# A change to a kernel

A Trainium2 kernel in raw Bass. Each change is traced through the code before it is run; then its result is given, and at the end why.

## The inputs

From the reference program:

~~~python
kernel_name = 'mk_flamingo_gated_d2_seqx_r8_b98d10'
~~~

The reference program's inputs, by name, type and shape:

~~~text
x: float32 [32, 128, 128]
ctx_1024: float32 [32, 128, 128]
g_xattn: float32 [2]
g_ffn: float32 [2]
L0_xattn_Wq: float32 [128, 128]
L0_xattn_bq: float32 [128]
L0_xattn_Wk: float32 [128, 128]
L0_xattn_bk: float32 [128]
L0_xattn_Wv: float32 [128, 128]
L0_xattn_bv: float32 [128]
L0_xattn_Wo: float32 [128, 128]
L0_xattn_bo: float32 [128]
L0_ffn_ln_scale: float32 [128]
L0_ffn_ln_bias: float32 [128]
L0_ffn_attn_w: float32 [128, 128]
L0_ffn_attn_b: float32 [128]
L0_ffn_gate_w: float32 [8, 128]
L0_ffn_w1: float32 [8, 128, 512]
L0_ffn_b1: float32 [8, 512]
L0_ffn_w2: float32 [8, 512, 128]
L0_ffn_b2: float32 [8, 128]
L0_ffn_next_w: float32 [128, 128]
L0_ffn_next_b: float32 [128]
L1_xattn_Wq: float32 [128, 1024]
L1_xattn_Wk: float32 [128, 1024]
L1_xattn_Wv: float32 [128, 1024]
L1_xattn_Wo: float32 [1024, 128]
L1_xattn_bo: float32 [128]
L1_ffn_router_w: float32 [8, 128]
L1_ffn_gate_w: float32 [8, 352, 128]
L1_ffn_up_w: float32 [8, 352, 128]
L1_ffn_down_w: float32 [8, 128, 352]
~~~

## The kernel

This version passes the check below. Parts that the changes do not touch are left out, as marked.

~~~python
from contextlib import ExitStack
import numpy as np
import concourse.bass as bass
from concourse import mybir
ALU = mybir.AluOpType
ACT = mybir.ActivationFunctionType
F32 = mybir.dt.float32
F16 = mybir.dt.float16
BF16 = mybir.dt.bfloat16
AX = mybir.AxisListType
P = 128
B = 32
PAIRS = B // 2
H = 16
D0 = P // H
G = 32
HD1 = 64
E = 8
H0 = 4
I1 = 352
# ... lines 21 to 26 stand in the diff
    for n, (lhsT, rhs) in enumerate(pairs):
        last = nc.tensor.matmul(out, lhsT, rhs, start=start and n == 0, stop=stop and n == len(pairs) - 1,
                                skip_group_check=True)
    return last
class Setup:
    pass
# ... lines 33 to 51 stand in the diff
    k.attn_wT = sb("attn_wT", [P, P])
    k.next_wT = sb("next_wT", [P, P])
    k.ffn_cols = sb("ffn_cols", [P, 4])
# ... lines 55 to 68 left out
    k.rows_cleared = ctx.enter_context(nc.semaphore("rows_cleared"))
    k.x_landed = ctx.enter_context(nc.semaphore("x_landed"))
    k.ffn0_landed = ctx.enter_context(nc.semaphore("ffn0_landed"))
    with ExitStack() as tmp:
        def tb(name, shape, dt=F32):
            return tmp.enter_context(nc.sbuf_tensor(name, shape, dt))
# ... lines 75 to 81 stand in the diff
        numbers = tb("numbers", [P, B], mybir.dt.int32)
        empty_row = tb("empty_row", [P, ROW])
        router = tb("router", [E, P])
        router_c = tb("router_c", [E, P])
        router_bn = tb("router_bn", [E, 8])
        gu = tb("gu", [P, 2, 3, E, P])
        down = k.cT[:, :, :, :].rearrange("p a b n -> p (a b n)").bitcast(F32)[:, 0:E * I1].rearrange("p (e i) -> p e i", e=E)
# ... lines 89 to 101 stand in the diff
        for w in range(3):
            for q in range(2):
                jobs.append(("t", big_landed, [(big[:, w, (4 * q + n) * P:(4 * q + n + 1) * P], P, P) for n in range(4)],
                             ("copy", bigT[:, w, 4 * q:4 * q + 4, :].rearrange("p a n -> p (a n)"))))
        bigT_jobs = len(jobs)
        for w, dst in ((0, k.gateT), (1, k.upT)):
# ... lines 108 to 110 left out
        for c, (c0, rows) in enumerate(CHUNKS):
# ... lines 112 to 122 left out
        total = {}
        with nc.Block() as block:
            @block.sync
            def _(sp):
                def load(dst, src, landed):
                    sp.dma_start(dst, src).then_inc(landed, 16)
# ... lines 129 to 131 left out
                load(k.gates[:, 0:2], on_all(A["g_xattn"]), g_landed)
                load(k.gates[:, 2:4], on_all(A["g_ffn"]), g_landed)
                for n, name in enumerate(("L0_xattn_Wq", "L0_xattn_Wk", "L0_xattn_Wv", "L0_xattn_Wo",
# ... lines 135 to 141 stand in the diff
                    load(k.x_sb[:, b0:b0 + 8, 0:P], A["x"][b0:b0 + 8].rearrange("b t d -> t b d"), k.x_landed)
                    load(k.ctx_sb[:, b0:b0 + 8, :], A["ctx_1024"][b0:b0 + 8].rearrange("b t d -> t b d"), k.x_landed)
                for n, name in enumerate(("L1_xattn_Wq", "L1_xattn_Wk", "L1_xattn_Wv")):
# ... lines 145 to 164 left out
                         A["L0_ffn_b1"].rearrange("e (c p) -> p (e c)", p=P), k.ffn0_landed)
                    load(k.b2[:, :], A["L0_ffn_b2"].rearrange("e p -> p e"), k.ffn0_landed)
            k.x_total, k.ffn0_total = total[k.x_landed.name], total[k.ffn0_landed.name]
# ... lines 168 to 184 stand in the diff
                                        fill=1.0, base=0, pattern=[[-1, H], [0, P]], channel_multiplier=1)\
                    .then_inc(const_ready, 1)
                for n, copies in enumerate((slice(0, 4, 2), slice(1, 4, 2), slice(0, 2), slice(2, 4))):
                    part = k.stack_sel[:, n, :, copies, :]
# ... lines 189 to 196 left out
            def _(pe):
                pe.wait_ge(const_ready, 6)
                seen = set()
# ... lines 200 to 206 stand in the diff
                    for a, b, *c in parts:
                        if kind == "t":
                            rows, width = b, c[0]
# ... lines 210 to 213 left out
                            at += P
                    last.then_inc(moved_ready, 1)
            @block.vector
# ... lines 217 to 226 stand in the diff
                dve.wait_ge(centred, 2)
                nc.vector.tensor_scalar(router_c[:, :], router[:, :], router_bn[:, 6:7], None, ALU.subtract).then_inc(centred, 1)
                dve.wait_ge(tg_ready, 1)
                splits = 0
                for n, (kind, need, parts, target) in enumerate(jobs):
                    dve.wait_ge(moved_ready, n + 1)
                    what, dst = target[0], target[1]
                    width = sum(c[0] if c else P for _, _, *c in parts)
                    src = banks[n % 8][0:dst.shape[0], 0:width]
                    if kind == "m":
                        src = src.rearrange("p (a n) -> p a n", n=P)
                    if what == "copy":
                        nc.vector.tensor_copy(dst, src).then_inc(evacuated, 1)
                    elif what == "gate":
                        nc.vector.tensor_scalar(dst, src, k.tg[:, 0:1], None, ALU.mult).then_inc(evacuated, 1)
                    else:
                        factor = {"split": 1.0, "scaled": float(HD1) ** -0.5, "gated": k.tg[:, 1:2]}[what]
                        nc.vector.tensor_scalar(dst, src, factor, None, ALU.mult).then_inc(split_hi, 1)
                        splits += 1
                        dve.wait_ge(split_hi, splits)
                        nc.vector.scalar_tensor_tensor(out=target[2], in0=src, scalar=factor, in1=dst,
                                                       op0=ALU.mult, op1=ALU.subtract).then_inc(evacuated, 1)
                dve.wait_ge(evacuated, len(jobs))
                dve.wait_ge(numbered, 2)
                dve.wait_ge(const_ready, 6)
def alone(nc, dve, carrier, semaphore, value):
    dve.wait_ge(semaphore, value)
    nc.vector.tensor_copy(carrier[:, 1:2], carrier[:, 0:1])
def normalise(nc, pool, stats, x_b, out, work, s, count):
    nc.gpsimd.tensor_tensor(work[:, 0:1], stats[:, 1:2], work[:, 3:4], ALU.add).then_inc(s, 1)
    nc.gpsimd.tensor_tensor(out, x_b, stats[:, 0:1].broadcast_to([P, P]), ALU.subtract).then_inc(s, 1)
    pool.wait_ge(s, count + 2)
    nc.gpsimd.tensor_tensor(work[:, 1:2], work[:, 0:1], work[:, 2:3], ALU.pow).then_inc(s, 1)
# ... lines 260 to 456 stand in the diff
            return ctx.enter_context(nc.sbuf_tensor("f0_" + name, shape, dt))
        def sem(name):
            return ctx.enter_context(nc.semaphore("f0_" + name))
        carrier = sb("carrier", [P, 3])
        bn = sb("bn", [P, 2, 2, 6])
        stats = sb("stats", [P, 2, 2, 2])
        work = sb("work", [P, 2, 2, 4])
        xn = sb("xn", [P, 2, 2, P])
# ... lines 465 to 469 left out
        bank = [ctx.enter_context(nc.psum_tensor(f"f0_bank{n}", [P, 512], F32)) for n in range(8)]
        names = ("primed bn_done stats_ready norm_step once_ready twice_ready T_moved T_ready attn_done xa_ready "
                 "hid_done hid_ready eo_done eo_ready next_done outT_ready back_done x_done").split()
        (primed, bn_done, stats_ready, norm_step, once_ready, twice_ready, T_moved, T_ready, attn_done, xa_ready,
         hid_done, hid_ready, eo_done, eo_ready, next_done, outT_ready, back_done, x_done) = map(sem, names)
        GROUPS = E
        with nc.Block() as block:
            @block.vector
            def _(dve):
                nc.vector.memset(work[:, :, :, 2:3], -0.5).then_inc(primed, 1)
                nc.vector.memset(carrier[:, 0:2], 0.0).then_inc(primed, 1)
                nc.vector.memset(work[:, :, :, 3:4], EPS).then_inc(primed, 1)
# ... lines 482 to 572 left out
def second_attention(nc, k):
    Q = 4
    with ExitStack() as ctx:
        def sb(name, shape, dt=F32):
            return ctx.enter_context(nc.sbuf_tensor("l1_" + name, shape, dt))
        def sem(name):
            return ctx.enter_context(nc.semaphore("l1_" + name))
        carrier = sb("carrier", [P, 3])
        taker = sb("taker", [P, 2])
        bn = sb("bn", [P, 2, 6])
        stats = sb("stats", [P, 2, 2])
        work = sb("work", [P, 2, 4])
        xn = sb("xn", [P, 2, P])
        bias_row = sb("bias_row", [P, P])
        T_hi = sb("T_hi", [P, P], F16)
        T_lo = sb("T_lo", [P, P], F16)
# ... lines 589 to 591 left out
        neg_max = sb("neg_max", [P, H])
        neg_maxT = sb("neg_maxT", [P, P], BF16)
        probs = sb("probs", [P, H, P])
        inv = sb("inv", [P, H])
# ... lines 596 to 608 left out
        def row(t, n):
            return t[:, bass.ds(n, 1), 0:P].rearrange("p a n -> p (a n)")
        with nc.Block() as block:
# ... lines 612 to 624 left out
                def statistics(n, w):
                    nc.vector.bn_stats(bn[:, w, :], row(k.x_sb, n)).then_inc(bn_done, 1)
                    alone(nc, dve, carrier, bn_done, n + 1)
                    nc.vector.bn_aggr(stats[:, w, :], bn[:, w, :]).then_inc(stats_ready, 1)
                def transposed_lo(n):
                    dve.wait_ge(T_hi_ready, n + 1)
                    nc.vector.tensor_tensor(T_lo[:, :], tz_bank[:, 0:P], T_hi[:, :], ALU.subtract).then_inc(T_lo_ready, 1)
# ... lines 632 to 636 left out
                def maxima(n, w, q):
                    dve.wait_ge(scored, Q * n + q + 1)
                    nc.vector.tensor_reduce(neg_max[:, Q * q:Q * q + Q], a_ring(w, q)[:, :].rearrange("p (h n) -> p h n", h=Q),
                                            AX.X, ALU.max, negate=True).then_inc(max_ready, 1)
                def maxima_out(n, w):
                    dve.wait_ge(maxT_moved, n + 1)
                    nc.vector.tensor_copy(neg_maxT[0:H, :], a_ring(w, Q)[0:H, 0:P]).then_inc(maxT_ready, 1)
# ... lines 644 to 688 left out
                def normal(n, w):
                    pool.wait_ge(stats_ready, n + 1)
                    normalise(nc, pool, stats[:, w, :], row(k.x_sb, n), xn[:, w, :], work[:, w, :], norm_step, 3 * n).then_inc(xn_ready, 1)
# ... lines 692 to 707 left out
                def transposed_hi(n):
                    act.wait_ge(T_moved, n + 1)
                    nc.scalar.activation(T_hi[:, :], tz_bank[:, 0:P], ACT.Copy).then_inc(T_hi_ready, 1)
# ... lines 711 to 734 left out
            def _(pe):
                pe.wait_ge(primed, 6)
                def transpose(n, w, wait=True):
                    pe.wait_ge(xn_ready, n + 1)
                    if wait:
                        pe.wait_ge(Z_ready, Q * n)
                    nc.tensor.transpose(tz_bank[:, 0:P], xn[:, w, :], k.ident[:, :]).then_inc(T_moved, 1)
# ... lines 742 to 769 left out
                def transpose_maxima(n, w):
                    pe.wait_ge(max_ready, Q * n + Q)
                    nc.tensor.transpose(a_ring(w, Q)[0:H, 0:P], neg_max[:, :], k.ident[:, :]).then_inc(maxT_moved, 1)
# ... lines 773 to 783 left out
                def weigh(n, w, m):
                    if m % 2 == 0:
                        pe.wait_ge(exp_done, Q * n + m // 2 + 3)
                    pe.wait_ge(summed, 16 * n + 2 * m + 2)
                    for h in range(2):
                        last = nc.tensor.matmul(pv_bank[m % 2][:, h * (P + 1):(h + 1) * (P + 1)], probs[:, 2 * m + h, :],
                                                Z[:, w, 2 * m + h, :], start=True, stop=True)
                    last.then_inc(pv_done, 1)
                transpose(0, 0, wait=False)
                for q in range(Q):
                    project_x(0, 0, q, wait=False)
                    project_context(0, 0, q)
                    score_by_query(0, 0, q, wait=False)
                transpose_maxima(0, 0)
                transpose(1, 1)
                with pe.Fori(0, PAIRS) as i:
                    for u in range(2):
                        n, f, w = 2 * i + u, 2 * i + u + 1, 1 - u
                        for q in range(Q):
# ... lines 803 to 809 left out
                            if q:
                                weigh(n, u, 2 * q - 1)
# ... lines 812 to 819 stand in the diff
    BE = B * E
    with ExitStack() as ctx:
        def sb(name, shape, dt=F32):
            return ctx.enter_context(nc.sbuf_tensor("r_" + name, shape, dt))
        def sem(name):
            return ctx.enter_context(nc.semaphore("r_" + name))
# ... lines 826 to 830 left out
        first = sb("first", [P, B])
        onehot = sb("onehot", [P, B, E], BF16)
        before = sb("before", [P, P], BF16)
# ... lines 834 to 846 left out
        bank = [ctx.enter_context(nc.psum_tensor(f"r_bank{n}", [P, 512], F32)) for n in range(5)]
        names = "primed ones_ready copied T_moved xT_ready routed chose ranked step slots_ready scattered".split()
        primed, ones_ready, copied, T_moved, xT_ready, routed, chose, ranked, step, slots_ready, scattered = map(sem, names)
# ... lines 850 to 948 left out
def second_ffn(nc, k, out):
    U = 3
# ... lines 951 to 953 left out
        def sb(name, shape, dt=F32):
            return ctx.enter_context(nc.sbuf_tensor("f1_" + name, shape, dt))
        def sem(name):
            return ctx.enter_context(nc.semaphore("f1_" + name))
        rows = sb("rows", [P, TILES + U, ROW])
        carrier = sb("carrier", [P, 3])
        bn = sb("bn", [P, U, 6])
        stats = sb("stats", [P, U, 2])
# ... lines 962 to 970 left out
        taker = sb("taker", [P, 3])
        token = sb("token", [P, U], mybir.dt.uint32)
        bank = [ctx.enter_context(nc.psum_tensor(f"f1_bank{n}", [P, 512], F32)) for n in range(8)]
# ... lines 974 to 1111 left out
~~~

## The check

Each version is built for the chip and then run in the instruction-level simulator with its race detector on. The run must end, and the outputs must be finite and agree with the reference within bounds. A version can fail by a data race, a semaphore race, a deadlock, NaN or inf, wrong values, a read of memory that it has not written, or a refusal by the build. The simulator fills memory that was never written with NaN and refuses most reads of bytes that still belong to an earlier tile.

## Change 1, to the kernel above

~~~diff
--- before.py
+++ after.py
@@ -21,6 +21,7 @@
 CHUNKS = ((0, 128), (128, 128), (256, 96))
 EPS = 1e-5
 TILES = B + E - 1
+AHEAD = 3
 ROW = P + 4
 def both_products(nc, out, pairs, start=True, stop=True):
     last = None
@@ -33,19 +34,18 @@
 def load_and_prepare(nc, ctx, A, k):
     def sb(name, shape, dt=F32):
         return ctx.enter_context(nc.sbuf_tensor(name, shape, dt))
-    k.x_sb = sb("x_sb", [P, B + 2, ROW])
-    k.ctx_sb = sb("ctx_sb", [P, B + 2, P])
-    k.cT = sb("cT", [P, 2, B + 1, P], F16)
+    k.x_sb = sb("x_sb", [P, B + AHEAD, ROW])
+    k.ctx_sb = sb("ctx_sb", [P, B + AHEAD, P])
+    k.cT = sb("cT", [P, 2, B + 2, P], F16)
     k.cT_hi, k.cT_lo = k.cT[:, 0], k.cT[:, 1]
     k.ident = sb("ident", [P, P])
     k.gates = sb("gates", [P, 4])
     k.tg = sb("tg", [P, 4])
     k.pick_head = sb("pick_head", [P, H, P], BF16)
     k.stack_sel = sb("stack_sel", [P, 4, H, 4, D0], F16)
-    k.ones32 = sb("ones32", [P, G])
     k.w0T_hi = sb("w0T_hi", [P, 3, P], F16)
     k.w0T_lo = sb("w0T_lo", [P, 3, P], F16)
-    k.wo0 = sb("wo0", [P, 4, P])
+    k.wo0 = sb("wo0", [P, P])
     k.bias0 = sb("bias0", [P, 3])
     k.bv0 = sb("bv0", [P, P])
     k.bo = sb("bo", [P, 2, P])
@@ -75,7 +75,6 @@
         def sem(name):
             return tmp.enter_context(nc.semaphore(name))
         small = tb("small", [P, 6, P])
-        wo_spread = tb("wo_spread", [P, 4, 4, G])
         big = tb("big", [P, 3, H * HD1])
         bigT = tb("bigT", [P, 3, 8, P])
         wo1 = tb("wo1", [P, 8, P])
@@ -89,13 +88,12 @@
         banks = [tmp.enter_context(nc.psum_tensor(f"setup_bank{n}", [P, 512], F32)) for n in range(8)]
         small_landed, big_landed, gu_landed = sem("small_landed"), sem("big_landed"), sem("gu_landed")
         g_landed, tg_ready, zeroed, const_ready = sem("g_landed"), sem("tg_ready"), sem("zeroed"), sem("const_ready")
-        spread_ready, moved_ready, evacuated = sem("spread_ready"), sem("moved_ready"), sem("evacuated")
+        moved_ready, evacuated = sem("moved_ready"), sem("evacuated")
         split_hi, numbered, centred = sem("split_hi"), sem("numbered"), sem("centred")
         jobs = []
         for n in range(3):
             jobs.append(("t", small_landed, [(small[:, n, :], P, P)], ("split", k.w0T_hi[:, n, :], k.w0T_lo[:, n, :])))
-        jobs.append(("t", spread_ready, [(wo_spread[:, j].rearrange("p c g -> p (c g)"), P, P) for j in range(4)],
-                     ("gate", k.wo0[:, :, :].rearrange("p j n -> p (j n)"), 0)))
+        jobs.append(("t", small_landed, [(small[:, 3, :], P, P)], ("gate", k.wo0[:, :])))
         for n, dst in ((4, k.attn_wT), (5, k.next_wT)):
             jobs.append(("t", small_landed, [(small[:, n, :], P, P)], ("copy", dst[:, :])))
         jobs.append(("t", centred, [(router_c[:, :], P, E)], ("copy", k.routerT[:, :])))
@@ -135,7 +133,7 @@
                                           "L0_ffn_attn_w", "L0_ffn_next_w")):
                     load(small[:, n, :], A[name], small_landed)
                 load(router[:, :], A["L1_ffn_router_w"], small_landed)
-                sp.wait_ge(zeroed, 11)
+                sp.wait_ge(zeroed, 9)
                 sp.dma_start(k.sorted_rows.rearrange("(j p) w -> p j w", p=P),
                              empty_row[:, :].rearrange("p (a w) -> p a w", a=1).broadcast_to([P, TILES + 3, ROW])).then_inc(k.rows_cleared, 16)
                 for b0 in range(0, B, 8):
@@ -168,17 +166,15 @@
             @block.gpsimd
             def _(pool):
                 nc.gpsimd.memset(k.ident[:, :], 0.0).then_inc(zeroed, 1)
-                nc.gpsimd.memset(wo_spread[:, :, :, :], 0.0).then_inc(zeroed, 1)
                 nc.gpsimd.memset(k.stack_sel[:, :, :, :, :], 0.0).then_inc(zeroed, 1)
                 nc.gpsimd.memset(k.pick_head[:, :, :], 0.0).then_inc(zeroed, 1)
-                nc.gpsimd.memset(k.ones32[:, :], 1.0).then_inc(zeroed, 1)
-                nc.gpsimd.memset(k.x_sb[:, B:B + 2, :], 0.0).then_inc(zeroed, 1)
+                nc.gpsimd.memset(k.x_sb[:, B:B + AHEAD, :], 0.0).then_inc(zeroed, 1)
                 nc.gpsimd.memset(k.x_sb[:, 0:B, P:ROW], 0.0).then_inc(zeroed, 1)
                 nc.gpsimd.memset(empty_row[:, 0:P], 0.0).then_inc(zeroed, 1)
                 nc.gpsimd.memset(empty_row[:, P:ROW], float(B * P)).then_inc(zeroed, 1)
                 nc.gpsimd.iota(numbers[:, :], pattern=[[P, B]], base=0, channel_multiplier=1).then_inc(zeroed, 1)
-                nc.gpsimd.memset(k.ctx_sb[:, B:B + 2, :], 0.0).then_inc(zeroed, 1)
-                pool.wait_ge(zeroed, 11)
+                nc.gpsimd.memset(k.ctx_sb[:, B:B + AHEAD, :], 0.0).then_inc(zeroed, 1)
+                pool.wait_ge(zeroed, 9)
                 nc.gpsimd.affine_select(out=k.ident[:, :], in_=k.ident[:, :], compare_op=ALU.not_equal, fill=1.0,
                                         base=0, pattern=[[-1, P]], channel_multiplier=1).then_inc(const_ready, 1)
                 nc.gpsimd.affine_select(out=k.pick_head[:, :, :], in_=k.pick_head[:, :, :], compare_op=ALU.not_equal,
@@ -200,7 +196,7 @@
                 for n, (kind, need, parts, target) in enumerate(jobs):
                     if need.name not in seen:
                         seen.add(need.name)
-                        pe.wait_ge(need, {spread_ready.name: 1, centred.name: 3, evacuated.name: bigT_jobs}.get(need.name, total.get(need.name)))
+                        pe.wait_ge(need, {centred.name: 3, evacuated.name: bigT_jobs}.get(need.name, total.get(need.name)))
                     if n >= 8:
                         pe.wait_ge(evacuated, n - 7)
                     at = 0
@@ -217,10 +213,8 @@
             def _(dve):
                 nc.vector.memset(k.downT[CHUNKS[2][1]:P, 2, :, :], 0.0).then_inc(numbered, 1)
                 dve.wait_ge(small_landed, total[small_landed.name])
-                dve.wait_ge(zeroed, 11)
+                dve.wait_ge(zeroed, 9)
                 nc.vector.tensor_copy(k.x_sb[:, 0:B, P], numbers[:, :]).then_inc(numbered, 1)
-                nc.vector.tensor_copy(wo_spread[:, :, :, 0:D0],
-                                      small[:, 3, :].rearrange("p (j c d) -> p j c d", j=4, c=4)).then_inc(spread_ready, 1)
                 nc.vector.bn_stats(router_bn[:, 0:6], router[:, :]).then_inc(centred, 1)
                 dve.wait_ge(centred, 1)
                 nc.vector.bn_aggr(router_bn[:, 6:8], router_bn[:, 0:6]).then_inc(centred, 1)
@@ -260,197 +254,316 @@
     pool.wait_ge(s, count + 3)
     return nc.gpsimd.tensor_tensor(out, out, work[:, 1:2].broadcast_to([P, P]), ALU.mult)
 def first_attention(nc, k):
+    R = 4
     with ExitStack() as ctx:
         def sb(name, shape, dt=F32):
             return ctx.enter_context(nc.sbuf_tensor("l0_" + name, shape, dt))
         def sem(name):
             return ctx.enter_context(nc.semaphore("l0_" + name))
         carrier = sb("carrier", [P, 3])
+        taker = sb("taker", [P, 2])
         bn = sb("bn", [P, 2, 6])
         stats = sb("stats", [P, 2, 2])
         work = sb("work", [P, 2, 4])
         xn = sb("xn", [P, 2, 2, P])
         bias_row = sb("bias_row", [P, P])
-        T_hi = sb("T_hi", [P, 4, P], F16)
-        T_lo = sb("T_lo", [P, 4, P], F16)
-        qk_hi = sb("qk_hi", [P, 2, 2 * P], F16)
-        qk_lo = sb("qk_lo", [P, 2, 2 * P], F16)
-        stack = sb("stack", [P, 2, 4, 2, P], F16)
+        T_hi = sb("T_hi", [P, P], F16)
+        T_lo = sb("T_lo", [P, P], F16)
+        qk_hi = sb("qk_hi", [P, 2, P], F16)
+        qk_lo = sb("qk_lo", [P, 2, P], F16)
+        stack = sb("stack", [P, 2, 2, 4, P], F16)
         V = sb("V", [P, 2, H, G])
-        neg_max = sb("neg_max", [P, 2, H])
-        neg_maxT = sb("neg_maxT", [P, 2, P], BF16)
-        probs = sb("probs", [P, 2, 4, 4, P])
-        inv = sb("inv", [P, 2, 4 * P])
-        heads_out = sb("heads_out", [P, 2, 4 * P])
-        bank = [ctx.enter_context(nc.psum_tensor(f"l0_bank{n}", [P, 4, 512], F32)) for n in range(2)]
-        primed, bn_done, stats_ready = sem("primed"), sem("bn_done"), sem("stats_ready")
-        norm_step, xn_ready, bias_added = sem("norm_step"), sem("xn_ready"), sem("bias_added")
-        T_moved, T_hi_ready, T_lo_ready, kept = sem("T_moved"), sem("T_hi_ready"), sem("T_lo_ready"), sem("kept")
-        qk_done, qk_hi_ready, qk_lo_ready = sem("qk_done"), sem("qk_hi_ready"), sem("qk_lo_ready")
-        v_done, V_ready = sem("v_done"), sem("V_ready")
-        stacked, stack_q, stack_k = sem("stacked"), sem("stack_q"), sem("stack_k")
-        scored, max_ready, maxT_moved, maxT_ready = sem("scored"), sem("max_ready"), sem("maxT_moved"), sem("maxT_ready")
-        shifted, exp_done = sem("shifted"), sem("exp_done")
-        pv_done, inv_ready, heads_ready = sem("pv_done"), sem("inv_ready"), sem("heads_ready")
-        projected, x_done, kept_pad = sem("projected"), sem("x_done"), sem("kept_pad")
+        neg_max = sb("neg_max", [P, H])
+        neg_maxT = sb("neg_maxT", [P, P], BF16)
+        probs = sb("probs", [P, R, 4 * P])
+        sums = sb("sums", [P, 4 * P])
+        inv = sb("inv", [P, H])
+        heads_out = sb("heads_out", [P, P])
+        headsT = sb("headsT", [P, P])
+        score_bank = [ctx.enter_context(nc.psum_tensor(f"l0_score{n}", [P, 512], F32)) for n in range(R)]
+        front_bank, stack_bank, misc_bank, sum_bank = (
+            ctx.enter_context(nc.psum_tensor(f"l0_{name}", [P, 512], F32)) for name in ("front", "stack_bank", "misc", "sum_bank"))
+        names = ("primed bn_done stats_ready norm_step xn_ready bias_added T_moved T_hi_ready T_lo_ready qk_done qk_hi_ready "
+                 "qk_lo_ready v_done V_ready q_stacked k_stacked stack_q stack_k scored max_ready maxT_moved maxT_ready shifted "
+                 "exp_done pv_done sums_ready sums_moved inv_ready heads_ready heads_moved headsT_ready projected x_done").split()
+        (primed, bn_done, stats_ready, norm_step, xn_ready, bias_added, T_moved, T_hi_ready, T_lo_ready, qk_done, qk_hi_ready,
+         qk_lo_ready, v_done, V_ready, q_stacked, k_stacked, stack_q, stack_k, scored, max_ready, maxT_moved, maxT_ready, shifted,
+         exp_done, pv_done, sums_ready, sums_moved, inv_ready, heads_ready, heads_moved, headsT_ready, projected, x_done) = map(sem, names)
+        def row(t, n):
+            return t[:, bass.ds(n, 1), 0:P].rearrange("p a n -> p (a n)")
         with nc.Block() as block:
             @block.vector
             def _(dve):
-                nc.vector.memset(carrier[:, 2:3], 0.0).then_inc(kept, 1)
-                nc.vector.memset(k.cT[:, :, B, :], 0.0).then_inc(kept_pad, 1)
                 nc.vector.memset(V[:, :, :, :], 1.0).then_inc(primed, 1)
-                nc.vector.memset(neg_maxT[:, :, :], 0.0).then_inc(primed, 1)
+                nc.vector.memset(neg_maxT[:, :], 0.0).then_inc(primed, 1)
+                nc.vector.memset(taker[:, :], 0.0).then_inc(primed, 1)
                 nc.vector.memset(work[:, :, 2:3], -0.5).then_inc(primed, 1)
                 nc.vector.memset(carrier[:, 0:2], 0.0).then_inc(primed, 1)
                 nc.vector.memset(work[:, :, 3:4], EPS).then_inc(primed, 1)
                 dve.wait_ge(k.x_landed, k.x_total)
                 nc.vector.tensor_scalar(bias_row[:, :], k.bo[:, 0, :], k.tg[:, 0:1], None, ALU.mult).then_inc(primed, 1)
-                dve.wait_ge(primed, 6)
-                def statistics(i, done):
-                    for u in range(2):
-                        nc.vector.bn_stats(bn[:, u, :], k.x_sb[:, bass.ds(2 * i + u, 1), 0:P]).then_inc(bn_done, 1)
-                    alone(nc, dve, carrier, bn_done, 2 * done + 2)
-                    for u in range(2):
-                        nc.vector.bn_aggr(stats[:, u, :], bn[:, u, :]).then_inc(stats_ready, 1)
-                statistics(0, 0)
-                with dve.Fori(0, PAIRS) as i:
-                    dve.wait_ge(T_hi_ready, i + 1)
-                    nc.vector.tensor_tensor(T_lo[:, :, :].rearrange("p a n -> p (a n)"), bank[0][:, 0, :],
-                                            T_hi[:, :, :].rearrange("p a n -> p (a n)"), ALU.subtract).then_inc(T_lo_ready, 1)
-                    dve.wait_ge(qk_hi_ready, 2 * i + 2)
-                    for n in range(2):
-                        nc.vector.scalar_tensor_tensor(out=qk_lo[:, n, :], in0=bank[0][:, 1, n * 256:n * 256 + 256],
-                                                       scalar=k.bias0[:, n:n + 1], in1=qk_hi[:, n, :],
+                dve.wait_ge(primed, 7)
+                def statistics(n, w):
+                    nc.vector.bn_stats(bn[:, w, :], row(k.x_sb, n)).then_inc(bn_done, 1)
+                    alone(nc, dve, carrier, bn_done, n + 1)
+                    nc.vector.bn_aggr(stats[:, w, :], bn[:, w, :]).then_inc(stats_ready, 1)
+                def transposed_lo(n):
+                    dve.wait_ge(T_hi_ready, 2 * n + 2)
+                    nc.vector.tensor_tensor(T_lo[:, :], front_bank[:, 0:P], T_hi[:, :], ALU.subtract).then_inc(T_lo_ready, 1)
+                    nc.vector.tensor_tensor(row(k.cT_lo, n), front_bank[:, P:2 * P], row(k.cT_hi, n), ALU.subtract).then_inc(T_lo_ready, 1)
+                def projected_lo(n):
+                    dve.wait_ge(qk_hi_ready, 2 * n + 2)
+                    for m in range(2):
+                        nc.vector.scalar_tensor_tensor(out=qk_lo[:, m, :], in0=front_bank[:, (2 + m) * P:(3 + m) * P],
+                                                       scalar=k.bias0[:, m:m + 1], in1=qk_hi[:, m, :],
                                                        op0=ALU.add, op1=ALU.subtract).then_inc(qk_lo_ready, 1)
-                    dve.wait_ge(v_done, i + 1)
-                    for u in range(2):
-                        nc.vector.tensor_tensor(V[:, u, :, 0:D0], bank[0][:, 2, u * P:u * P + P].rearrange("p (h d) -> p h d", h=H),
-                                                k.bv0[:, :].rearrange("p (h d) -> p h d", h=H), ALU.add).then_inc(V_ready, 1)
-                    dve.wait_ge(stacked, i + 1)
-                    nc.vector.tensor_copy(stack[:, 0].rearrange("p j u n -> p (j u n)"),
-                                          bank[1][:, 0:2, :].rearrange("p a n -> p (a n)")).then_inc(stack_q, 1)
-                    dve.wait_ge(xn_ready, 4 * i + 4)
-                    statistics(i + 1, i + 1)
-                    for u in range(2):
-                        dve.wait_ge(scored, 2 * i + u + 1)
-                        nc.vector.tensor_reduce(neg_max[:, u, :], bank[u][:, :, :].rearrange("p r (j n) -> p r j n", j=4),
-                                                AX.X, ALU.max, negate=True).then_inc(max_ready, 1)
-                        dve.wait_ge(maxT_moved, 2 * i + u + 1)
-                        nc.vector.tensor_copy(neg_maxT[0:H, u, :], bank[u][0:H, 0, 0:P]).then_inc(maxT_ready, 1)
-                    for u in range(2):
-                        dve.wait_ge(pv_done, 2 * i + u + 1)
-                        nc.vector.reciprocal(inv[:, u, :], bank[u][:, 1, :]).then_inc(inv_ready, 1)
-                        dve.wait_ge(inv_ready, 2 * i + u + 1)
-                        nc.vector.tensor_tensor(heads_out[:, u, :], bank[u][:, 0, :], inv[:, u, :], ALU.mult).then_inc(heads_ready, 1)
-                    for u in range(2):
-                        dve.wait_ge(projected, 2 * i + u + 1)
-                        dve.wait_ge(bias_added, 2 * i + u + 1)
-                        x_b = k.x_sb[:, bass.ds(2 * i + u, 1), 0:P]
-                        nc.vector.tensor_tensor(x_b.rearrange("p a n -> p (a n)"), bank[u][:, 2, 0:P],
-                                                x_b.rearrange("p a n -> p (a n)"), ALU.add).then_inc(x_done, 1)
+                def values(n, w):
+                    dve.wait_ge(v_done, n + 1)
+                    nc.vector.tensor_tensor(V[:, w, :, 0:D0], misc_bank[:, 0:P].rearrange("p (h d) -> p h d", h=H),
+                                            k.bv0[:, :].rearrange("p (h d) -> p h d", h=H), ALU.add).then_inc(V_ready, 1)
+                def stacked_q(n, w):
+                    dve.wait_ge(q_stacked, n + 1)
+                    nc.vector.tensor_copy(stack[:, w, 0].rearrange("p j n -> p (j n)"), stack_bank[:, :]).then_inc(stack_q, 1)
+                def maxima(n, r):
+                    dve.wait_ge(scored, R * n + r + 1)
+                    nc.vector.tensor_reduce(neg_max[:, 4 * r:4 * r + 4], score_bank[r][:, :].rearrange("p (j n) -> p j n", j=4),
+                                            AX.X, ALU.max, negate=True).then_inc(max_ready, 1)
+                def maxima_out(n):
+                    dve.wait_ge(maxT_moved, n + 1)
+                    nc.vector.tensor_copy(neg_maxT[0:H, :], misc_bank[0:H, P:2 * P]).then_inc(maxT_ready, 1)
+                def divide(n):
+                    O = sum_bank[:, :].rearrange("p (h g) -> p h g", g=G)
+                    dve.wait_ge(sums_moved, n + 1)
+                    nc.vector.reciprocal(inv[:, :], O[:, :, D0]).then_inc(inv_ready, 1)
+                    dve.wait_ge(inv_ready, n + 1)
+                    nc.vector.tensor_tensor(heads_out[:, :].rearrange("p (h d) -> p h d", h=H), O[:, :, 0:D0],
+                                            inv[:, :].rearrange("p (h a) -> p h a", a=1).broadcast_to([P, H, D0]), ALU.mult)\
+                        .then_inc(heads_ready, 1)
+                def heads_transposed(n):
+                    dve.wait_ge(heads_moved, n + 1)
+                    nc.vector.tensor_copy(headsT[:, :], misc_bank[:, 2 * P:3 * P]).then_inc(headsT_ready, 1)
+                def add_to_x(n):
+                    dve.wait_ge(projected, n + 1)
+                    dve.wait_ge(bias_added, n + 1)
+                    nc.vector.tensor_tensor(row(k.x_sb, n), misc_bank[:, 3 * P:4 * P], row(k.x_sb, n), ALU.add).then_inc(x_done, 1)
+                def step(n, w, first=False):
+                    maxima_out(n)
+                    stacked_q(n + 1, 1 - w)
+                    transposed_lo(n + 2)
+                    if not first:
+                        divide(n - 1)
+                    projected_lo(n + 2)
+                    values(n + 1, 1 - w)
+                    if not first:
+                        heads_transposed(n - 1)
+                    dve.wait_ge(xn_ready, 2 * n + 4)
+                    statistics(n + 3, 1 - w)
+                    if not first:
+                        add_to_x(n - 1)
+                    for r in range(R):
+                        maxima(n + 1, r)
+                for n in range(3):
+                    if n == 2:
+                        dve.wait_ge(xn_ready, 2)
+                    statistics(n, n % 2)
+                transposed_lo(0)
+                projected_lo(0)
+                values(0, 0)
+                transposed_lo(1)
+                stacked_q(0, 0)
+                projected_lo(1)
+                for r in range(R):
+                    maxima(0, r)
+                step(0, 0, first=True)
+                step(1, 1)
+                with dve.Fori(1, PAIRS) as i:
+                    for w in range(2):
+                        step(2 * i + w, w)
+                divide(B - 1)
+                heads_transposed(B - 1)
+                add_to_x(B - 1)
             @block.gpsimd
             def _(pool):
-                pool.wait_ge(primed, 6)
-                def one_pair(i, done):
-                    for u in range(2):
-                        pool.wait_ge(stats_ready, 2 * done + u + 1)
-                        x_b = k.x_sb[:, bass.ds(2 * i + u, 1), 0:P].rearrange("p a n -> p (a n)")
-                        c_b = k.ctx_sb[:, bass.ds(2 * i + u, 1), :].rearrange("p a n -> p (a n)")
-                        normalise(nc, pool, stats[:, u, :], x_b, xn[:, u, 0, :], work[:, u, :], norm_step,
-                                  6 * done + 3 * u).then_inc(xn_ready, 1)
-                        nc.gpsimd.tensor_copy(xn[:, u, 1, :], c_b).then_inc(xn_ready, 1)
-                one_pair(0, 0)
-                with pool.Fori(0, PAIRS) as i:
-                    pool.wait_ge(xn_ready, 4 * i + 4)
-                    pool.wait_ge(T_lo_ready, i + 1)
-                    for u in range(2):
-                        x_b = k.x_sb[:, bass.ds(2 * i + u, 1), 0:P].rearrange("p a n -> p (a n)")
-                        nc.gpsimd.tensor_tensor(x_b, x_b, bias_row[:, :], ALU.add).then_inc(bias_added, 1)
-                    for dst, src in ((k.cT_hi, T_hi), (k.cT_lo, T_lo)):
-                        nc.gpsimd.tensor_copy(dst[:, bass.ts(i, 2), :], src[:, 1:4:2, :]).then_inc(kept, 1)
-                    one_pair(i + 1, i + 1)
+                pool.wait_ge(primed, 7)
+                def normal(n, w, free=True):
+                    pool.wait_ge(stats_ready, n + 1)
+                    if free:
+                        pool.wait_ge(T_moved, n - 1)
+                    normalise(nc, pool, stats[:, w, :], row(k.x_sb, n), xn[:, w, 0, :], work[:, w, :], norm_step, 3 * n).then_inc(xn_ready, 1)
+                    nc.gpsimd.tensor_copy(xn[:, w, 1, :], row(k.ctx_sb, n)).then_inc(xn_ready, 1)
+                    pool.wait_ge(xn_ready, 2 * n + 2)
+                    nc.gpsimd.tensor_tensor(taker[:, 1:2], taker[:, 0:1], taker[:, 0:1], ALU.add)
+                    nc.gpsimd.tensor_tensor(row(k.x_sb, n), row(k.x_sb, n), bias_row[:, :], ALU.add).then_inc(bias_added, 1)
+                normal(0, 0, free=False)
+                normal(1, 1, free=False)
+                normal(2, 0)
+                normal(3, 1)
+                normal(4, 0)
+                with pool.Fori(1, PAIRS) as i:
+                    for w in range(2):
+                        normal(2 * i + w + 3, 1 - w)
             @block.scalar
             def _(act):
-                with act.Fori(0, PAIRS) as i:
-                    act.wait_ge(T_moved, i + 1)
-                    act.wait_ge(kept, 2 * i + 1)
-                    nc.scalar.activation(T_hi[:, :, :].rearrange("p a n -> p (a n)"), bank[0][:, 0, :], ACT.Copy).then_inc(T_hi_ready, 1)
-                    act.wait_ge(qk_done, i + 1)
-                    for n in range(2):
-                        nc.scalar.activation(qk_hi[:, n, :], bank[0][:, 1, n * 256:n * 256 + 256], ACT.Identity,
-                                             bias=k.bias0[:, n:n + 1]).then_inc(qk_hi_ready, 1)
-                    act.wait_ge(stacked, i + 1)
-                    nc.scalar.activation(stack[:, 1].rearrange("p j u n -> p (j u n)"),
-                                         bank[1][:, 2:4, :].rearrange("p a n -> p (a n)"), ACT.Copy).then_inc(stack_k, 1)
-                    for u in range(2):
-                        for r in range(4):
-                            act.wait_ge(shifted, 8 * i + 4 * u + r + 1)
-                            nc.scalar.activation(probs[:, u, r].rearrange("p j n -> p (j n)"), bank[u][:, r, :], ACT.Exp,
-                                                 scale=float(D0) ** -0.5).then_inc(exp_done, 1)
+                act.wait_ge(primed, 7)
+                nc.scalar.activation(carrier[:, 2:3], carrier[:, 0:1], ACT.Exp).then_inc(exp_done, R)
+                def transposed_hi(n):
+                    act.wait_ge(T_moved, n + 1)
+                    nc.scalar.activation(T_hi[:, :], front_bank[:, 0:P], ACT.Copy).then_inc(T_hi_ready, 1)
+                    nc.scalar.activation(row(k.cT_hi, n), front_bank[:, P:2 * P], ACT.Copy).then_inc(T_hi_ready, 1)
+                def projected_hi(n):
+                    act.wait_ge(qk_done, n + 1)
+                    for m in range(2):
+                        nc.scalar.activation(qk_hi[:, m, :], front_bank[:, (2 + m) * P:(3 + m) * P], ACT.Identity,
+                                             bias=k.bias0[:, m:m + 1]).then_inc(qk_hi_ready, 1)
+                def stacked_k(n, w):
+                    act.wait_ge(k_stacked, n + 1)
+                    nc.scalar.activation(stack[:, w, 1].rearrange("p j n -> p (j n)"), stack_bank[:, :], ACT.Copy).then_inc(stack_k, 1)
+                def exponentials(n, r):
+                    act.wait_ge(shifted, R * n + r + 1)
+                    nc.scalar.activation(probs[:, r, :], score_bank[r][:, :], ACT.Exp, scale=float(D0) ** -0.5).then_inc(exp_done, 1)
+                def sums_out(n):
+                    act.wait_ge(pv_done, n + 1)
+                    nc.scalar.activation(sums[:, :], sum_bank[:, :], ACT.Copy).then_inc(sums_ready, 1)
+                def step(n, w, first=False):
+                    if not first:
+                        sums_out(n - 1)
+                    transposed_hi(n + 2)
+                    exponentials(n, 0)
+                    stacked_k(n + 1, 1 - w)
+                    exponentials(n, 1)
+                    projected_hi(n + 2)
+                    exponentials(n, 2)
+                    exponentials(n, 3)
+                transposed_hi(0)
+                projected_hi(0)
+                transposed_hi(1)
+                stacked_k(0, 0)
+                projected_hi(1)
+                step(0, 0, first=True)
+                step(1, 1)
+                with act.Fori(1, PAIRS) as i:
+                    for w in range(2):
+                        step(2 * i + w, w)
+                sums_out(B - 1)
             @block.tensor
             def _(pe):
-                pe.wait_ge(primed, 6)
-                with pe.Fori(0, PAIRS) as i:
-                    for u in range(2):
-                        pe.wait_ge(xn_ready, 4 * i + 2 * u + 2)
-                        for n in range(2):
-                            last = nc.tensor.transpose(bank[0][:, 0, (2 * u + n) * P:(2 * u + n + 1) * P], xn[:, u, n, :], k.ident[:, :])
+                pe.wait_ge(primed, 7)
+                def transpose(n, w, first=False):
+                    pe.wait_ge(xn_ready, 2 * n + 2)
+                    if not first:
+                        pe.wait_ge(qk_lo_ready, 2 * n)
+                    for m in range(2):
+                        last = nc.tensor.transpose(front_bank[:, m * P:m * P + P], xn[:, w, m, :], k.ident[:, :])
                     last.then_inc(T_moved, 1)
-                    pe.wait_ge(T_lo_ready, i + 1)
-                    for n in range(2):
-                        last = both_products(nc, bank[0][:, 1, n * 256:n * 256 + 256].rearrange("p (u n) -> p u n", u=2),
-                                             [(w[:, n, :], t[:, n:4:2, :]) for w, t in ((k.w0T_hi, T_hi), (k.w0T_lo, T_hi), (k.w0T_hi, T_lo))])
+                def project(n, first=False):
+                    pe.wait_ge(T_lo_ready, 2 * n + 2)
+                    for m, (hi, lo) in enumerate(((T_hi[:, :], T_lo[:, :]), (row(k.cT_hi, n), row(k.cT_lo, n)))):
+                        last = both_products(nc, front_bank[:, (2 + m) * P:(3 + m) * P],
+                                             [(v[:, m, :], t) for v, t in ((k.w0T_hi, hi), (k.w0T_lo, hi), (k.w0T_hi, lo))])
                     last.then_inc(qk_done, 1)
-                    for u in range(2):
-                        last = both_products(nc, bank[0][:, 2, u * P:u * P + P],
-                                             [(t[:, 2 * u + 1, :], w[:, 2, :]) for w, t in ((k.w0T_hi, T_hi), (k.w0T_lo, T_hi), (k.w0T_hi, T_lo))])
+                def project_values(n, first=False):
+                    if not first:
+                        pe.wait_ge(maxT_ready, n)
+                    last = both_products(nc, misc_bank[:, 0:P], [(row(t, n), v[:, 2, :]) for v, t in
+                                                                 ((k.w0T_hi, k.cT_hi), (k.w0T_lo, k.cT_hi), (k.w0T_hi, k.cT_lo))])
                     last.then_inc(v_done, 1)
-                    pe.wait_ge(qk_lo_ready, 2 * i + 2)
-                    for n in range(2):
-                        for j in range(4):
-                            sel = [k.stack_sel[:, 2 * n + part, 4 * j:4 * j + 4].rearrange("p h c d -> p (h c d)") for part in range(2)]
-                            last = both_products(nc, bank[1][:, 2 * n + j // 2, (j % 2) * 256:(j % 2) * 256 + 256],
-                                                 [(sel[0], qk_hi[:, n, :]), (sel[1], qk_lo[:, n, :])])
-                    last.then_inc(stacked, 1)
-                    pe.wait_ge(stack_q, i + 1)
-                    pe.wait_ge(stack_k, i + 1)
-                    pe.wait_ge(V_ready, 2 * i + 2)
-                    for u in range(2):
-                        for j in range(4):
-                            for r in range(4):
-                                rows = slice(G * r, G * r + G)
-                                last = nc.tensor.matmul(bank[u][:, r, j * P:j * P + P], stack[rows, 0, j, u, :], stack[rows, 1, j, u, :],
-                                                        start=True, stop=True, tile_position=(G * r, 0))
-                        last.then_inc(scored, 1)
-                    for u in range(2):
-                        pe.wait_ge(max_ready, 2 * i + u + 1)
-                        nc.tensor.transpose(bank[u][0:H, 0, 0:P], neg_max[:, u, :], k.ident[:, :]).then_inc(maxT_moved, 1)
-                        pe.wait_ge(maxT_ready, 2 * i + u + 1)
-                        for r in range(4):
-                            rows = slice(G * r, G * r + G)
-                            for j in range(4):
-                                nc.tensor.matmul(bank[u][:, r, j * P:j * P + P], k.pick_head[:, 4 * r + j, :], neg_maxT[:, u, :],
-                                                 start=j == 0, stop=False, skip_group_check=True)
-                            for j in range(4):
-                                last = nc.tensor.matmul(bank[u][:, r, j * P:j * P + P], stack[rows, 1, j, u, :], stack[rows, 0, j, u, :],
-                                                        start=False, stop=j == 3, tile_position=(G * r, 0), skip_group_check=True)
-                            last.then_inc(shifted, 1)
-                    for u in range(2):
-                        pe.wait_ge(exp_done, 8 * i + 4 * u + 4)
-                        for r in range(4):
-                            for j in range(4):
-                                nc.tensor.matmul(bank[u][G * r:G * r + G, 0, j * P:j * P + P], V[:, u, 4 * j + r, :], probs[:, u, r, j, :],
-                                                 start=True, stop=True, tile_position=(0, G * r))
-                        for r in range(4):
-                            last = nc.tensor.matmul(bank[u][G * r:G * r + G, 1, :], k.ones32[:, :], probs[:, u, r].rearrange("p j n -> p (j n)"),
-                                                    start=True, stop=True, tile_position=(0, G * r))
+                def stack_up(n, m, done, first=False):
+                    if m == 0:
+                        pe.wait_ge(qk_lo_ready, 2 * n + 2)
+                        if not first:
+                            pe.wait_ge(stack_k, n)
+                    else:
+                        pe.wait_ge(stack_q, n + 1)
+                    for j in range(4):
+                        sel = [k.stack_sel[:, 2 * m + part, 4 * j:4 * j + 4].rearrange("p h c d -> p (h c d)") for part in range(2)]
+                        last = both_products(nc, stack_bank[:, j * P:j * P + P], [(sel[0], qk_hi[:, m, :]), (sel[1], qk_lo[:, m, :])])
+                    last.then_inc(done, 1)
+                def score_by_query(n, w, r):
+                    pe.wait_ge(stack_k, n + 1)
+                    pe.wait_ge(exp_done, R * n + r + 1)
+                    rows = slice(G * r, G * r + G)
+                    for j in range(4):
+                        last = nc.tensor.matmul(score_bank[r][:, j * P:j * P + P], stack[rows, w, 0, j, :], stack[rows, w, 1, j, :],
+                                                start=True, stop=True, tile_position=(G * r, 0))
+                    last.then_inc(scored, 1)
+                def transpose_maxima(n, back=True):
+                    pe.wait_ge(max_ready, R * n + R)
+                    pe.wait_ge(V_ready, n + 1)
+                    if back:
+                        pe.wait_ge(x_done, n - 1)
+                    nc.tensor.transpose(misc_bank[0:H, P:2 * P], neg_max[:, :], k.ident[:, :]).then_inc(maxT_moved, 1)
+                def score_by_key(n, w, r):
+                    if r == 0:
+                        pe.wait_ge(maxT_ready, n + 1)
+                    rows = slice(G * r, G * r + G)
+                    for j in range(4):
+                        nc.tensor.matmul(score_bank[r][:, j * P:j * P + P], k.pick_head[:, 4 * r + j, :], neg_maxT[:, :],
+                                         start=j == 0, stop=False, skip_group_check=True)
+                    for j in range(4):
+                        last = nc.tensor.matmul(score_bank[r][:, j * P:j * P + P], stack[rows, w, 1, j, :], stack[rows, w, 0, j, :],
+                                                start=False, stop=j == 3, tile_position=(G * r, 0), skip_group_check=True)
+                    last.then_inc(shifted, 1)
+                def weigh(n, w, r, first=False):
+                    pe.wait_ge(exp_done, R * n + r + R + 1)
+                    if r == 0:
+                        pe.wait_ge(V_ready, n + 1)
+                        if not first:
+                            pe.wait_ge(heads_ready, n)
+                    for j in range(4):
+                        last = nc.tensor.matmul(sum_bank[G * r:G * r + G, j * P:j * P + P], V[:, w, 4 * j + r, :],
+                                                probs[:, r, j * P:j * P + P], start=True, stop=True, tile_position=(0, G * r))
+                    if r == R - 1:
                         last.then_inc(pv_done, 1)
-                    for u in range(2):
-                        pe.wait_ge(heads_ready, 2 * i + u + 1)
-                        last = both_products(nc, bank[u][:, 2, 0:P],
-                                             [(heads_out[:, u, j * P:j * P + P], k.wo0[:, j, :]) for j in range(4)])
-                        last.then_inc(projected, 1)
-                    pe.wait_ge(x_done, 2 * i + 2)
+                def transpose_sums(n):
+                    pe.wait_ge(sums_ready, n + 1)
+                    for j in range(4):
+                        last = nc.tensor.transpose(sum_bank[:, j * P:j * P + P], sums[:, j * P:j * P + P], k.ident[:, :])
+                    last.then_inc(sums_moved, 1)
+                def transpose_heads(n, values=None):
+                    pe.wait_ge(heads_ready, n + 1)
+                    if values is not None:
+                        pe.wait_ge(V_ready, values + 1)
+                    nc.tensor.transpose(misc_bank[:, 2 * P:3 * P], heads_out[:, :], k.ident[:, :]).then_inc(heads_moved, 1)
+                def project_heads(n):
+                    pe.wait_ge(headsT_ready, n + 1)
+                    nc.tensor.matmul(misc_bank[:, 3 * P:4 * P], headsT[:, :], k.wo0[:, :], start=True, stop=True).then_inc(projected, 1)
+                def step(n, w, first=False, back=True):
+                    transpose(n + 2, w)
+                    stack_up(n + 1, 0, q_stacked)
+                    transpose_maxima(n, back)
+                    if not first:
+                        transpose_sums(n - 1)
+                    score_by_key(n, w, 0)
+                    stack_up(n + 1, 1, k_stacked)
+                    score_by_key(n, w, 1)
+                    project(n + 2)
+                    project_values(n + 1)
+                    score_by_key(n, w, 2)
+                    if not first:
+                        transpose_heads(n - 1, n + 1)
+                    score_by_key(n, w, 3)
+                    if not first:
+                        project_heads(n - 1)
+                    for r in range(R):
+                        score_by_query(n + 1, 1 - w, r)
+                        weigh(n, w, r, first)
+                transpose(0, 0, first=True)
+                project(0)
+                project_values(0, first=True)
+                transpose(1, 1)
+                stack_up(0, 0, q_stacked, first=True)
+                stack_up(0, 1, k_stacked)
+                project(1)
+                for r in range(R):
+                    score_by_query(0, 0, r)
+                step(0, 0, first=True, back=False)
+                step(1, 1, back=False)
+                with pe.Fori(1, PAIRS) as i:
+                    for w in range(2):
+                        step(2 * i + w, w)
+                transpose_sums(B - 1)
+                transpose_heads(B - 1)
+                project_heads(B - 1)
 def first_ffn(nc, k):
     with ExitStack() as ctx:
         def sb(name, shape, dt=F32):
@@ -812,8 +925,8 @@
                             score_by_query(f, w, q)
                         transpose(f + 1, u)
                         weigh(n, u, 2 * Q - 2)
+                        weigh(n, u, 2 * Q - 1)
                         transpose_maxima(f, w)
-                        weigh(n, u, 2 * Q - 1)
 def route(nc, k):
     N = 4
     STEPS = B // N
~~~

### Trace

1. Hunks in order.
 - `AHEAD = 3`.
 - `x_sb`, `ctx_sb` grow to 35 rows and `cT` to 34; `ones32` goes; `wo0` becomes `[P, P]`.
 - `wo_spread` goes.
 - `spread_ready` goes; the four-part gate job becomes one transpose of `small[:, 3, :]`.
 - The `zeroed` waits go from 11 to 9 (sync, pool, vector); two memsets go, and the pads use `AHEAD`.
 - The PE wait table loses `spread_ready`, and vector loses the spread copy.
 - `first_attention` is rewritten: one row per step, a front two rows ahead, four score banks, and front, stack, misc and sum banks.
 - `second_attention`: `weigh(n, u, 2 * Q - 1)` moves ahead of `transpose_maxima(f, w)`.

2. Setup counts. The `zeroed` increments left are ident, stack_sel, pick_head, x pad, x tail columns, two for empty_row, iota and ctx pad: 9, equal to all three waits. `const_ready` is untouched. The gate job has one part, so `src` is `[P, 128]`, matching `k.wo0[:, :]`; PE waits for `small_landed` at its first use. `down` views 2816 fp32 of `cT`, or 11264 bytes, against 2·34·128·2 = 17408. Persistent bytes per partition: +528 +512 +512 −1536 −128 = −112, so space shrinks. PSUM holds 4 + 4 one-bank tensors, eight in all.

3. Row bounds. The last step is n = 31: `statistics(34)`, `normal(34)` (2·15+1+3), `transpose(33)`, `project(33)`, `values(32)`. Rows 0..34 of x and ctx exist and the pads are zeroed; `cT` rows 0..33 exist. Variance 0 on a pad meets `EPS`, so it stays finite. `kept_pad` used to zero `cT` row 32; that row is now written by `transposed_hi(32)` and `transposed_lo(32)`. Pad rows of x become `bias_row`, finite.

4. Primed. Increments: V, neg_maxT, taker, work, carrier, work, bias_row = 7, as waited. `exp_done` starts with R = 4 from ACT. `score_by_query(0, 0, r)` needs r+1 ≤ 4. `score_by_query(n+1, r)` needs 4n+r+5, which is 4 plus the exponentials through (n, r): the read of bank r is over. `weigh(n, r)` waits for the same number, so `probs[:, r]` is there.

5. Front bank. `transpose(n)` waits `qk_lo_ready` 2n, all of row n−1. Then T_moved, two ACT copies, DVE's `T_hi_ready` 2n+2, PE's `T_lo_ready` 2n+2, qk_done, qk_hi, qk_lo: a strict chain, so no two engines meet in the bank. T_hi and T_lo are rewritten only after qk_done of the row before. Could qk_hi of row n+2 overwrite what `stack_up(n+1, ·)` reads? `project(n+2)` follows both stack_ups on PE, and matmuls complete in program order per the Trainium skill's tensor engine page; it closes.

6. Stack bank. `stack_up(n,0)` waits stack_k ≥ n; part 1 waits stack_q ≥ n+1; the query waits stack_k ≥ n+1. Slot 1−w is rewritten after q_stacked(n+1), issued after all of PE step n−1, the slot's last readers.

7. Score banks. `maxima(n, r)` waits scored 4n+r+1; `transpose_maxima` waits max_ready 4n+4 before any by-key write. neg_max is rewritten after `maxima_out`, which waits maxT_moved. Column 4r+j matches `k.pick_head[:, 4 * r + j, :]`. Only j == 0 starts; its clear covers the bank, so later columns overwrite and then add, as the PSUM page describes.

8. Sum bank. `weigh` fills partitions 32r..32r+31 in columns of j; ACT copies after pv_done; the transposes wait sums_ready. Result column is 128j+32r+g = 32(4j+r)+g, so `(h g)` is by true head. V columns from 8 on are 1, so `O[:, :, D0]` is the sum. The next `weigh` waits heads_ready n, after both DVE reads. Each DVE instruction has one PSUM tensor input. heads_out has plain head order, agreeing with the unspread `wo0`. `divide(n)` waits for transposes issued after `transpose_heads(n-1)`, so heads_out is free.

9. Misc bank, the tightest. In step n: `transpose_maxima` waits V_ready n+1 and x_done n−1; `project_values(n+1)` waits maxT_ready n+1; `transpose_heads(n-1, n+1)` waits heads_ready n and V_ready n+2; `project_heads` waits headsT_ready n. Each PE write comes after DVE's preceding read of the bank. Steps 0 and 1 have no earlier x addition, so `back=False` is sound; step 2 needs x_done 1, given in DVE step 1. At the tail, does `transpose_heads(31)` meet DVE's `add_to_x(30)`? heads_ready 32 comes from a divide queued behind it on a strict FIFO engine, and that divide also waits for its reciprocal. Closed.

10. Pool. xn slot reuse: `normal(n)` waits T_moved n−1, so transpose n−2 is done. Stats slot: `statistics(n+3, 1-w)` waits xn_ready 2n+4, row n+1 of the same slot. `normalise` counts 3 per row from 3n. The bias add waits xn_ready 2n+2, after the subtract has read the row; `add_to_x` waits bias_added n+1.

11. Deadlock, prologue: PE transpose 0, project 0, values 0, transpose 1, stack 0 q, stack 0 k, project 1. DVE lo 0, qk_lo 0, values 0, lo 1, stacked_q 0, qk_lo 1. ACT hi 0, qk 0, hi 1, stacked_k 0, qk 1. The orders agree. `statistics(2, 0)` waits xn_ready 2, from `normal(0)`, which needs only stats 1.

12. Deadlock, step n = 2. PE `transpose(4)` needs `normal(4)`: stats 5 (DVE step 1) and T_moved 3. DVE starts with maxima_out(2), stacked_q(3), transposed_lo(4), then divide(1), needing sums_moved 2, issued on PE before the first by-key. ACT: sums_out(1), hi(4), exp 0, stacked_k(3), exp 1, projected_hi(4); PE issues key 0, stack k, key 1, project(4) in that order. Heads, projection, query and weigh follow. No cycle. The last trip has the same waits, and the tail calls (sums_out, divide, heads, project, add) are paired on all engines.

13. Last hunk. `weigh(n,u,7)` waits summed 16n+16; `pv_bank[1]` is shared with m = 5. Delaying `transpose_maxima` matters only if the summing waits on maxT_moved before giving that count. The summing and priming lines are left out, so no cycle can be shown. The write order in the pv banks is unchanged, since weigh 6 still precedes 7.

14. Weighing. No fault follows from the printed lines. The riskiest new access is PE's reuse of the misc bank, closed by `pe.wait_ge(V_ready, values + 1)` and `pe.wait_ge(x_done, n - 1)`. The remaining risk is the unseen consumer in step 13, which could only be a hang. Forecast: it passes.

Verdict before the run: it passes the check (chance of passing: 80 in 100).

### Result

The version passed the check.

## Why change 1 passed

A near version deadlocked:

~~~text
DeadlockException: Deadlock detected!
simulate(): machine quiescent with 57 timeline(s) still parked — deadlock:
  core 0 I-1051: parked on SemWait { wait: SyncWait { sync_type: semaphore, id: 123, ant_name: Some("l0_T_lo_ready"), wait_mode: sem_ge_imm, wait_value: Some(4), wait_reg: None }, receive_overhead_ns: 29 }
  core 0 I-1714: parked on SemWait { wait: SyncWait { sync_type: semaphore, id: 97, ant_name: Some("barrier_Pool_Activation_PE_DVE_SP_release"), wait_mode: sem_ge_imm, wait_value: Some(1), wait_reg: None }, receive_overhead_ns: 0 }
  core 0 I-478: parked on SemWait { wait: SyncWait { sync_type: semaphore, id: 122, ant_name: Some("l0_T_hi_r
~~~

From that version to this one:

~~~diff
--- before.py
+++ after.py
@@ -367,9 +367,10 @@
                         dve.wait_ge(xn_ready, 2)
                     statistics(n, n % 2)
-                for n in range(2):
-                    transposed_lo(n)
-                    projected_lo(n)
+                transposed_lo(0)
+                projected_lo(0)
                 values(0, 0)
+                transposed_lo(1)
                 stacked_q(0, 0)
+                projected_lo(1)
                 for r in range(R):
                     maxima(0, r)
@@ -434,9 +435,9 @@
                     exponentials(n, 2)
                     exponentials(n, 3)
-                for n in range(2):
-                    transposed_hi(n)
-                    projected_hi(n)
-                    if n == 0:
-                        stacked_k(0, 0)
+                transposed_hi(0)
+                projected_hi(0)
+                transposed_hi(1)
+                stacked_k(0, 0)
+                projected_hi(1)
                 step(0, 0, first=True)
                 step(1, 1)
@@ -552,6 +553,6 @@
                 transpose(1, 1)
                 stack_up(0, 0, q_stacked, first=True)
+                stack_up(0, 1, k_stacked)
                 project(1)
-                stack_up(0, 1, k_stacked)
                 for r in range(R):
                     score_by_query(0, 0, r)
~~~

It could most easily have broken in the prologue of `first_attention`, where rows 0 and 1 overlap by hand across three in-order queues.

The near version had a cycle. ACT ran `stacked_k(0, 0)` before `transposed_hi(1)`, so it waited for `k_stacked` 1. PE issued `project(1)` ahead of `stack_up(0, 1, k_stacked)`, and `project(1)` waits `T_lo_ready` 2·1+2 = 4. DVE's `transposed_lo(1)` waits `T_hi_ready` 4, which only ACT's `transposed_hi(1)` completes.

The message prints I-1051 on `l0_T_lo_ready` with value 4, likely PE in `project(1)`. The I-478 line is cut at `l0_T_hi_r`, likely DVE. The ACT wait is not printed.

The passing version puts `transposed_hi(1)` before `stacked_k(0, 0)`, which breaks that cycle. PE's `stack_up(0, 1, k_stacked)` now precedes `project(1)`. It waits `stack_q` 1, so DVE's `stacked_q(0, 0)` had to precede `projected_lo(1)`, and does. On ACT, `stacked_k(0, 0)` also precedes `projected_hi(1)`, though no wait requires that order, since PE's `project(1)` does not wait for `stack_k`.

The same PE order keeps `qk_hi` intact: `qk_done` 2 comes after both row-0 stacks have read it. The deciding rule, which the near version's deadlock bears out, is that a blocked wait holds every later instruction in that engine's queue.

On a chip. No chip run of this version is shown, and a pass in the simulator leaves that open.

The trace in hindsight. Step 11 decided it: it lists the three prologue orders as they stand and finds them compatible, though it does not spell out the waits one by one. Step 5's point that `project(n+2)` follows both stack-ups holds in the prologue too, where `project(1)` follows both for row 0.



Step 13 rested on left-out summing lines. The pass settles its open doubt, in the simulator only: moving `weigh(n, u, 2 * Q - 1)` ahead of `transpose_maxima(f, w)` causes no hang there.

To carry over. When a software-pipelined prologue is reordered by hand, write each engine's calls in issue order with the count each waits for, and check that no increment sits behind a wait that depends on it, here `transposed_hi(1)` behind `stacked_k(0, 0)`.
